# A change to a kernel

A Trainium2 kernel in Tile. Each change is traced through the code before it is run; then its result is given, and at the end why.

## The inputs

The reference program's inputs, by name, type and shape:

~~~text
x: float32 [3750, 256]
src: int32 [60000]
dst: int32 [60000]
edge_type_8: int32 [60000]
L0_gnn_conv_weights: float32 [8, 4, 256, 64]
L0_gnn_attn_l: float32 [8, 4, 64]
L0_gnn_attn_r: float32 [8, 4, 64]
L0_gnn_h_bias: float32 [256]
L0_ffn_attention_mask: float32 [8, 1, 1, 512]
L0_ffn_wr: float32 [256, 1]
L0_ffn_br: float32 [1]
L0_ffn_w1: float32 [256, 1024]
L0_ffn_b1: float32 [1024]
L0_ffn_w2: float32 [1024, 256]
L0_ffn_b2: float32 [256]
L1_gnn_W: float32 [256, 256]
L1_gnn_att_src: float32 [4, 64]
L1_gnn_att_dst: float32 [4, 64]
L1_gnn_bias: float32 [256]
L1_ffn_Wr: float32 [256, 8]
L1_ffn_br: float32 [8]
L1_ffn_W1: float32 [8, 256, 512]
L1_ffn_b1: float32 [8, 512]
L1_ffn_W2: float32 [8, 512, 256]
L1_ffn_b2: float32 [8, 256]
L1_ffn_gamma: float32 [256]
L1_ffn_beta: float32 [256]
L2_gnn_Wq: float32 [256, 256]
L2_gnn_bq: float32 [256]
L2_gnn_Wk: float32 [256, 256]
L2_gnn_bk: float32 [256]
L2_gnn_Wv: float32 [256, 256]
L2_gnn_bv: float32 [256]
L2_gnn_Wskip: float32 [256, 256]
L2_gnn_bskip: float32 [256]
L2_gnn_gamma: float32 [256]
L2_gnn_beta: float32 [256]
L2_ffn_gate_w: float32 [256, 8]
L2_ffn_gate_b: float32 [8]
L2_ffn_w1: float32 [8, 256, 1024]
L2_ffn_b1: float32 [8, 1024]
L2_ffn_w2: float32 [8, 1024, 256]
L2_ffn_b2: float32 [8, 256]
L3_gnn_W1: float32 [256, 256]
L3_gnn_b1: float32 [256]
L3_gnn_W2: float32 [256, 256]
L3_gnn_b2: float32 [256]
L3_gnn_a: float32 [1]
L3_ffn_gate_w: float32 [256, 16]
L3_ffn_gate_b: float32 [16]
L3_ffn_w1: float32 [16, 256, 512]
L3_ffn_b1: float32 [16, 512]
L3_ffn_w2: float32 [16, 512, 256]
L3_ffn_b2: float32 [16, 256]
L3_ffn_gamma: float32 [256]
L3_ffn_beta: float32 [256]
~~~

## The kernel

This version passes the check below. Parts that the changes do not touch are left out, as marked.

~~~python
from contextlib import ExitStack
import numpy as np
import concourse.bacc as bacc
import concourse.bass as bass
import concourse.tile as tile
from concourse import mybir
from concourse.bass import ds
from concourse.masks import make_identity
F32 = mybir.dt.float32
BF16 = mybir.dt.bfloat16
I32 = mybir.dt.int32
U32 = mybir.dt.uint32
AF = mybir.ActivationFunctionType
ALU = mybir.AluOpType
AX = mybir.AxisListType
ET = mybir.EngineType
PSUM = bass.MemoryType.PSUM
DRAM = bass.MemoryType.DRAM
P = 128
N = 3750
NT = 30
NLAST = N - (NT - 1) * P
NP = NT * P
D = 256
E = 60000
EP, EC = 125, 480
NCH = 560
NB, BP = 5, 112
GC = 7
RB = 112
TD = 17
NV = TD + 1
SPLIT = 5
JS = 5
NQ = NV + SPLIT + JS
NCB = NQ * NT
CAPS = (90, 38, 30, 25, 23, 21, 19, 18, 17, 16, 15, 15, 14, 14, 13, 13, 12,
        12, 12, 11, 11, 11, 11, 10, 10, 10, 10, 10, 10, 3)
TILE_OF = [t for t, n in enumerate(CAPS) for _ in range(n)]
# ... lines 40 to 43 left out
HS = NT // 2
BIG = 1.0e30
TINY = 1.0e-37
PAD_KEY = 4096
PAD_LOC = 1024.0
def flat(ap, pat="p a b -> p (a b)"):
    return ap.rearrange(pat)
class Gnn:
    AHEAD = 2
    def __init__(self, tc, ins, out):
        self.tc, self.nc, self.ins, self.out = tc, tc.nc, ins, out
# ... lines 55 to 60 left out
    def pools(self, stack, **spec):
        got = []
        for name, bufs in spec.items():
            if bufs < 0:
                got.append(stack.enter_context(self.tc.tile_pool(name=name, bufs=-bufs, space=PSUM)))
            else:
                got.append(stack.enter_context(self.tc.tile_pool(name=name, bufs=bufs)))
        return got
    def regs(self, row, engine, max_val):
        _, vals = self.nc.values_load_multi_w_load_instructions(
            row, engines=[engine], min_val=0, max_val=max_val,
            skip_runtime_bounds_check_because="bounded by how the row is built on chip")
        return vals
    def load_w(self, pool, w, name):
        t = pool.tile([P, w.shape[0] // P, w.shape[1]], F32, name=name)
        self.nc.sync.dma_start(t, w.rearrange("(c p) n -> p c n", p=P))
        return t
    def load_row(self, pool, v, name, parts=P):
        t = pool.tile([parts, v.shape[0]], F32, name=name)
        self.nc.sync.dma_start(t, v.partition_broadcast(parts))
        return t
    def ln_stats(self, pool, src, name):
        nc = self.nc
        mv = pool.tile([P, NT, 2], F32, name=name + "_mv")
        rstd = pool.tile([P, NT], F32, name=name + "_rstd")
        st = pool.tile([P, NT, 6], F32, name=name + "_st")
# ... lines 87 to 92 left out
    def row_stats(self, mv, st, src, t):
        self.nc.vector.bn_stats(st, src[:, t, :])
        self.nc.vector.bn_aggr(mv[:, t, :], st)
# ... lines 96 to 98 left out
    def x_stats(self):
        mv = self.kept([P, NT, 2], F32, "x_mv")
        rstd = self.kept([P, NT], F32, "x_rstd")
        return mv, rstd
    def normed(self, out, src, stats, t):
        mv, rstd = stats
        self.nc.vector.tensor_scalar(out, src[:, t, :], mv[:, t, 0:1], rstd[:, t:t + 1],
                                     op0=ALU.subtract, op1=ALU.mult)
    def transposed(self, out, src, pp):
        ps = pp.tile([P, 2, P], F32, name="xT_ps")
# ... lines 109 to 119 left out
    def scatter(self, table, idx, src, group):
        inst = self.nc.gpsimd.indirect_dma_start(
            out=table, out_offset=bass.IndirectOffsetOnAxis(ap=idx, axis=0), in_=src, in_offset=None)
        self.tc.declare_no_dep(inst.ins, group=group, reason="scatters to different rows")
        self.tc.add_to_no_dep_group(group, inst.ins)
# ... lines 125 to 130 left out
        self.dram = stack.enter_context(self.tc.tile_pool(name="dram", bufs=1, space=DRAM))
        c = self.const
        self.ident = c.tile([P, P], F32, name="ident")
        make_identity(nc, self.ident)
        self.iota = c.tile([P, P], F32, name="iota")
        nc.gpsimd.iota(self.iota, pattern=[[1, P]], base=0, channel_multiplier=0,
                       allow_small_or_imprecise_dtypes=True)
        self.iota_p = c.tile([P, 1], F32, name="iota_p")
        nc.gpsimd.iota(self.iota_p, pattern=[[0, 1]], base=0, channel_multiplier=1,
                       allow_small_or_imprecise_dtypes=True)
        self.eps = c.tile([P, 1], F32, name="eps")
# ... lines 142 to 144 left out
        self.before = c.tile([P, P], F32, name="before")
        nc.vector.tensor_scalar(self.before, self.iota, self.iota_p, None, op0=ALU.is_gt)
        self.after = c.tile([P, P], F32, name="after")
        nc.vector.tensor_scalar(self.after, self.iota, self.iota_p, None, op0=ALU.is_lt)
# ... lines 149 to 163 left out
        ps = pp.tile([P, 2, P], F32, name="bin_ps")
# ... lines 165 to 176 left out
        end = pool.tile([parts, nb], F32, name="bin_end")
# ... lines 178 to 187 left out
        nc.gpsimd.iota(ids, pattern=[[1, n]], base=0, channel_multiplier=0,
                       allow_small_or_imprecise_dtypes=True)
        acc = pool.tile([1, n], F32, name="ct_acc")
# ... lines 191 to 193 left out
        nc.vector.tensor_scalar(out, acc, float(top), None, op0=ALU.min)
    def counting_sort(self, keep, rec, key_op, nb, tab, name, pad_rec=None):
        nc = self.nc
        row = keep.tile([EP, EC], I32, name=name + "_row")
# ... lines 198 to 230 left out
                slot = pool.tile([EP, EC], I32, name="slot")
                nc.vector.tensor_copy(slot, pos)
                hi = pool.tile([EP, EC], I32, name="hi")
# ... lines 234 to 236 left out
        group = self.new_group()
# ... lines 238 to 242 left out
        lo = pool.tile(list(key.shape), I32, name=name + "_lo")
        nc.vector.tensor_scalar(lo, key, 127, None, op0=ALU.bitwise_and)
        hi = pool.tile(list(key.shape), I32, name=name + "_hi")
        nc.vector.tensor_scalar(hi, key, 12, None, op0=ALU.arith_shift_right)
        nc.vector.scalar_tensor_tensor(out, hi, PAD_LOC, lo, op0=ALU.mult, op1=ALU.add)
# ... lines 248 to 281 left out
    def block_places(self, tab):
        nc = self.nc
        self.put_dram = self.dram.tile([EP, 2, EC], I32, name="put_dram")
        with ExitStack() as st:
# ... lines 286 to 292 left out
            T, S = new("T"), new("S")
# ... lines 294 to 386 left out
        nc.gpsimd.iota(ids, pattern=[[bp, nb]], base=0, channel_multiplier=1,
                       allow_small_or_imprecise_dtypes=True)
        ge = pool.tile([bp, nb, NT], F32, name=nm + "ge")
# ... lines 390 to 400 left out
        first, last = got
        nc.vector.scalar_tensor_tensor(first, ids, float(P), first, op0=ALU.mult, op1=ALU.add)
        nc.vector.tensor_scalar(first, first, float(E), None, op0=ALU.min)
# ... lines 404 to 406 left out
        at = pool.tile([bp, nb], I32, name=nm + "first2")
        nc.vector.tensor_scalar(at, first, 2.0, None, op0=ALU.mult)
# ... lines 409 to 420 left out
        nc.vector.tensor_scalar(kT, kT, float(PAD_KEY), None, op0=ALU.add)
# ... lines 422 to 436 left out
                junk = work.tile([EP, EC], F32, name="junk")
# ... lines 438 to 465 left out
            g0 = pool.tile([P, NCH], I32, name="g0")
# ... lines 467 to 471 left out
            self.g0_dram = self.dram.tile([P, NCH], I32, name="g0_dram")
# ... lines 473 to 517 left out
    def segments(self, pool, pp, kT, dT):
        nc = self.nc
        S = 3 * P + 1
# ... lines 521 to 532 left out
        last = self.dram.tile([NCH + 1], F32, name="key_last")
# ... lines 534 to 547 left out
        for H in (4, 8):
            B = RB // H
# ... lines 550 to 571 left out
    def dst_onehot(self, pool, c0):
        nc = self.nc
        rows = pool.tile([P, GC * P], BF16, name="rows")
        nc.sync.dma_start(rows, self.dl_dram[c0 * P:(c0 + GC) * P].partition_broadcast(P))
        t = pool.tile([P, GC * P], F32, name="ohT")
        nc.vector.tensor_scalar(t, rows, self.iota_p, None, op0=ALU.is_equal)
        return t
    def heads(self, pool, H):
        nc, B = self.nc, RB // H
# ... lines 581 to 589 left out
        same = pool.tile([RB, RB], F32, name="hd_same")
        nc.vector.tensor_scalar(same, hr, hc, None, op0=ALU.is_equal)
# ... lines 592 to 596 left out
    def attention(self, acc, table, idx, row, W, H, select, logits, with_max=False):
        nc = self.nc
        B, DH = RB // H, D // H
        C = 2 * B + 1
        S = 3 * P + 1
# ... lines 602 to 614 left out
                        gt = gp.tile([P, GC, wide], F32, name="gt")
# ... lines 616 to 669 left out
                    less = sp.tile([RB, H], F32, name="less")
# ... lines 671 to 674 left out
                    fac = sp.tile([P, H], F32, name="fac")
# ... lines 676 to 683 left out
        nc, DH = self.nc, D // H
        for i, gt in enumerate(gts):
# ... lines 686 to 706 left out
    def sum_to_nodes(self, acc, table, idx, loc, ct, width, finish, G=5, bufs=3):
# ... lines 708 to 715 left out
                    gt = gp.tile([P, G, width], F32, name="gt")
# ... lines 717 to 729 left out
        nc, ins = self.nc, self.ins
        R, H, DH = 8, 4, 64
        RH = R * H
# ... lines 733 to 752 left out
                xn = xp.tile([P, D], F32, name="xn")
                self.normed(xn, self.x, stats, t)
                xT = xp.tile([P, 2, P], F32, name="xT")
# ... lines 756 to 772 left out
        nc, R, H = self.nc, 8, 4
        self.feat = self.dram.tile([NP * R, D + H], F32, name="l0_feat")
        self.er_dram = self.dram.tile([P, NT * R * H], F32, name="l0_er_dram")
        with ExitStack() as st:
            pool, = self.pools(st, l0er=1)
            er = pool.tile([P, NT, R * H], F32, name="l0_er")
            def beside():
                self.over = self.edges.tile([EP, 1], F32, name="over")
                self.chunks_by_dst(tab, CAPS)
                self.block_places(tab)
# ... lines 783 to 785 left out
        nc, ins = self.nc, self.ins
        R, H, DH = 8, 4, 64
        RH = R * H
        feat = self.feat
# ... lines 790 to 794 left out
                er = tp.tile([P, NT, RH], F32, name="l0_er")
                nc.sync.dma_start(flat(er), self.er_dram)
                g0 = tp.tile([P, NCH], I32, name="g0")
                nc.sync.dma_start(g0, self.g0_dram)
                typ = tp.tile([P, NCH], I32, name="typ")
                nc.vector.tensor_scalar(typ, g0, 7, None, op0=ALU.bitwise_and)
                toh = tp.tile([P, NCH, R], F32, name="toh")
                nc.vector.tensor_tensor(toh, typ.unsqueeze(2).to_broadcast([P, NCH, R]),
                                        self.iota[:, :R].unsqueeze(1).to_broadcast([P, NCH, R]), ALU.is_equal)
                def select(c, tiles):
                    ohT = self.dst_onehot(ohp, c)
                    ps = pp.tile([P, GC, RH], F32, name="er_ps")
                    for j in range(GC):
                        nc.tensor.matmul(ps[:, j, :], ohT[:, j * P:(j + 1) * P],
                                         flat(er[:, ds(tiles[j], 1), :]), start=True, stop=True)
                    return c, ps
                def logits(out, gt, sel):
                    c, ps = sel
                    s = wp.tile([P, GC, R, H], F32, name="sel")
                    nc.vector.tensor_tensor(s, ps.rearrange("p g (r h) -> p g r h", r=R),
                                            toh[:, c:c + GC].unsqueeze(3).to_broadcast([P, GC, R, H]), ALU.mult)
                    l = wp.tile([P, GC, H], F32, name="l")
                    nc.vector.tensor_reduce(l, s.rearrange("p g r h -> p g h r"), AX.X, ALU.add)
                    nc.vector.tensor_tensor(l, l, gt[:, :, D:D + H], ALU.add)
                    nc.vector.scalar_tensor_tensor(out, l, 0.2, l, op0=ALU.mult, op1=ALU.max)
# ... lines 820 to 973 left out
                    def select(c, tiles):
                        ohT = self.dst_onehot(ohp, c)
                        ps = pp.tile([P, GC, H], F32, name="ad_ps")
                        for j in range(GC):
                            nc.tensor.matmul(ps[:, j, :], ohT[:, j * P:(j + 1) * P],
                                             node[:, ds(tiles[j], 1), :H].rearrange("p a h -> p (a h)"),
                                             start=True, stop=True)
                        return ps
                    def logits(out, gt, ps):
                        l = wp.tile([P, GC, H], F32, name="l")
                        nc.vector.tensor_tensor(l, ps, gt[:, :, D:D + H], ALU.add)
                        nc.vector.scalar_tensor_tensor(out, l, 0.2, l, op0=ALU.mult, op1=ALU.max)
# ... lines 986 to 1015 left out
    def l1_ffn(self):
        nc, ins = self.nc, self.ins
        X, F, T = 8, 512, 3
# ... lines 1019 to 1158 left out
                    def select(c, tiles):
                        ohT = self.dst_onehot(ohp, c)
                        ps = pp.tile([P, GC + 1, D], F32, name="q_ps")
                        for j in range(GC):
                            nc.tensor.matmul(ps[:, j, :], ohT[:, j * P:(j + 1) * P],
                                             flat(q[:, ds(tiles[j], 1), :]), start=True, stop=True)
                        return ps
                    def logits(out, gt, ps):
                        k = gt[:, :, D:]
                        nc.vector.tensor_tensor(k, k, ps[:, :GC], ALU.mult)
                        nc.vector.tensor_reduce(out, k.rearrange("p g (h d) -> p g h d", h=H), AX.X, ALU.add)
# ... lines 1170 to 1327 left out
    def l2_ffn(self, entry):
        nc, ins = self.nc, self.ins
        X, F = 8, 1024
# ... lines 1331 to 1333 left out
        ROWS = CCH * P
        with ExitStack() as st:
# ... lines 1336 to 1363 left out
            with ExitStack() as st2:
                ep, xp, pp, tp = self.pools(st2, f2e=2, f2w=2, f2p=-2, f2tp=-2)
                half = ROWS // 2
                for x in range(X):
                    w1 = self.load_w(ep, ins["L2_ffn_w1"][x], "f2_w1")
                    w2 = self.load_w(ep, ins["L2_ffn_w2"][x], "f2_w2")
                    b1 = ep.tile([P, FC], F32, name="f2_b1")
                    nc.sync.dma_start(b1, ins["L2_ffn_b1"][x].rearrange("(c p) -> p c", p=P))
                    b2 = self.load_row(ep, ins["L2_ffn_b2"][x], "f2_b2")
                    xT = xp.tile([P, 2, ROWS], F32, name="xT")
# ... lines 1374 to 1377 left out
                    hT = xp.tile([P, FC, ROWS], F32, name="hT")
                    for f in range(FC):
                        for q in range(2):
# ... lines 1381 to 1384 left out
                            nc.scalar.activation(hT[:, f, q * half:(q + 1) * half], ps, AF.Relu,
                                                 bias=b1[:, f:f + 1], scale=1.0)
                    for c in range(CCH):
# ... lines 1388 to 1390 left out
                        nc.vector.tensor_tensor(y, ps, b2, ALU.add)
                        r0 = x * ROWS + c * P
                        nc.sync.dma_start(ytab[r0:r0 + P], y)
            with ExitStack() as st2:
                cp, wp = self.pools(st2, f2c=1, f2o=2)
                G, FMAX = 5, 3.4028234663852886e38
                fill = {}
                for v in (0.0, 1e4, -1e4):
                    fill[v] = cp.tile([P, G, D], F32, name=f"fill{len(fill)}")
                    nc.vector.memset(fill[v], v)
                for t0 in range(0, NT, G):
                    y = wp.tile([P, G, D], F32, name="yg")
                    for j in range(G):
                        self.gather(y[:, j, :], ytab, back[:, t0 + j:t0 + j + 1])
                    nc.vector.tensor_tensor(y, y, wt[:, t0:t0 + G].unsqueeze(2).to_broadcast([P, G, D]), ALU.mult)
                    bad = wp.tile([P, G, D], F32, name="bad", bufs=3)
                    nc.vector.tensor_tensor(bad, y, y, ALU.not_equal)
                    nc.vector.copy_predicated(y, bad.bitcast(I32), fill[0.0])
                    for op, lim, v in ((ALU.is_gt, FMAX, 1e4), (ALU.is_lt, -FMAX, -1e4)):
                        bad = wp.tile([P, G, D], F32, name="bad", bufs=3)
# ... lines 1411 to 1416 stand in the diff
        with ExitStack() as outer:
            keep, = self.pools(outer, l3=1)
            self.load_by_src(keep)
            stats = self.ln_stats(keep, self.x, "l3")
            a = self.load_row(keep, ins["L3_gnn_a"], "l3_a")
            inv = {}
            W = D + 1
            acc = keep.tile([P, NT + 1, W], F32, name="l3_accu")
            def ones(gt, c0, g):
                nc.scalar.copy(gt[:, :, D], self.ones[:, :g])
            def inverse(name):
                r = keep.tile([P, NT], F32, name="l3_" + name)
                has = keep.tile([P, NT], F32, name="l3_has" + name)
                nc.vector.tensor_scalar(has, acc[:, :NT, D], 0.0, None, op0=ALU.is_gt)
                nc.vector.tensor_scalar(r, acc[:, :NT, D], 1.0, None, op0=ALU.max)
                nc.vector.reciprocal(r, r)
# ... lines 1433 to 1482 left out
    def l3_ffn(self, entry):
        nc, ins = self.nc, self.ins
        X, F, K = 16, 512, 2
# ... lines 1486 to 1488 left out
        with ExitStack() as st:
# ... lines 1490 to 1589 left out
            T = 3
            wp, pp = self.pools(st, f3o=3, f3op=-3)
            for t0 in range(0, NT, T):
                y = wp.tile([P, T, D], F32, name="f3_yall")
                nc.sync.dma_start(y, xtab[t0 * P:(t0 + T) * P].rearrange("(t p) d -> p t d", p=P))
                mv, rstd = wp.tile([P, T, 2], F32, name="f3_ymv"), wp.tile([P, T], F32, name="f3_yr")
                for t in range(t0, t0 + T):
# ... lines 1597 to 1607 left out
                    bn = wp.tile([P, 6], F32, name="bn")
                    self.row_stats(mv, bn, y, t - t0)
                self.inverse_std(rstd, mv)
                for t in range(t0, t0 + T):
                    row, x = y[:, t - t0, :], self.x[:, t, :]
                    nc.vector.scalar_tensor_tensor(row, row, mv[:, t - t0, 0:1], gamma, op0=ALU.subtract, op1=ALU.mult)
                    nc.vector.scalar_tensor_tensor(x, row, rstd[:, t - t0:t - t0 + 1], x, op0=ALU.mult, op1=ALU.add)
                self.store(t0, t0 + T)
class Regular(Gnn):
    AHEAD = 3
    behind = None
    def dst_onehot(self, pool, c0):
        nc = self.nc
        rows = pool.tile([P, GC * P], BF16, name="rows")
        nc.sync.dma_start(rows, self.dl_dram[c0 * P:(c0 + GC) * P].partition_broadcast(P))
        t = pool.tile([P, GC * P], F32, name="ohT", bufs=2)
        nc.scalar.activation(t, rows, AF.Abs, bias=self.iota_p, scale=-1.0)
        nc.scalar.activation(t, t, AF.Relu, bias=self.ones[:, 0:1], scale=-1.0)
        return t
    def onehot(self, wp, c):
        nc = self.nc
        oh = wp.tile([P, GC, P], F32, name="oh")
        for j in range(GC):
            nc.scalar.activation(oh[:, j, :], self.iota, AF.Abs, bias=self.dloc[:, c + j:c + j + 1],
# ... lines 1632 to 1647 stand in the diff
            st.enter_context(self.tc.manual_schedule(engines={ET.DVE, ET.PE, ET.Activation, ET.Pool}))
            gts, sel, weights, batch = {}, {}, {}, {}
            def joins(k):
                return k > 0 and TILE_OF[k] == TILE_OF[k - 1]
            def starts(k):
                return k == len(TILE_OF) or k % B == 0 or not joins(k)
            def fetch(g):
                gts[g] = gp.tile([P, GC, wide], F32, name="gt")
                for j in range(GC):
                    k = g * GC + j
                    self.gather(gts[g][:, j, :row], table, idx[:, k:k + 1])
            def choose(g):
                sel[g] = select(g * GC, TILE_OF[g * GC:(g + 1) * GC])
            def make_logits(g):
                if g % NG == 0:
                    c0 = g * GC
# ... lines 1664 to 1666 left out
                    seg = sp.tile([RB, S], F32, name="seg_b")
# ... lines 1668 to 1692 left out
            def softmax_2(batch):
# ... lines 1694 to 1709 left out
                if joins(batch["c0"]):
                    al = sp.tile([RB, 1], F32, name="al")
                    nc.vector.scalar_tensor_tensor(al, xs[:, B:B + 1], mc[:, 0:1], ends[:, 2 * C:2 * C + 1],
                                                   op0=ALU.subtract, op1=ALU.mult)
                    nc.scalar.activation(al, al, AF.Exp)
                prev = sp.tile([RB, 1], F32, name="prev")
                nc.vector.tensor_copy(prev, mc[:, P - 1:])
                m = None
                if with_max:
                    nc.tensor.transpose(m_ps, mc, self.ident[:RB, :RB])
                    m = wp.tile([P, B, H], F32, name="m")
                    nc.vector.tensor_tensor(m, m_ps.rearrange("p (h b) -> p b h", h=H),
                                            self.is_last[:, batch["c0"]:batch["c0"] + B].unsqueeze(2)
                                            .to_broadcast([P, B, H]), ALU.mult)
                weights[batch["c0"] // B] = dict(w=w, m=m, al=al, ends=ends, bank=bank)
            def scale_rows(g):
                s, j0, gt = weights[g // NG], g % NG * GC, gts[g]
                wj = s["w"][:, j0:j0 + GC, :]
                rows = gt[:, :, :D].rearrange("p g (h d) -> p g h d", h=H)
                nc.vector.tensor_tensor(rows, rows, wj.unsqueeze(3).to_broadcast([P, GC, H, DH]), ALU.mult)
                nc.scalar.copy(gt[:, :, D:D + H], wj)
# ... lines 1731 to 1737 stand in the diff
                for j in range(GC):
                    k = g * GC + j
                    if starts(k):
                        if len(ready) == SUMS:
                            add()
# ... lines 1743 to 1749 stand in the diff
                nc.vector.tensor_scalar(at, self.iota[:RB], ends[:, 2 * C + 1:], None, op0=ALU.is_equal)
                less = sp.tile([RB, H], F32, name="less")
                nc.vector.scalar_tensor_tensor(less, sh, s["al"], sh, op0=ALU.mult, op1=ALU.subtract)
# ... lines 1753 to 1768 stand in the diff
                if g + 1 < ALL:
                    fetch(g + 1)
                new = g % NG == 0 and NG <= g < ALL + NG
# ... lines 1772 to 1774 left out
                if g < ALL:
                    make_logits(g)
                if g + 1 < ALL:
# ... lines 1778 to 1783 stand in the diff
                    k = g - NG
                    oh = self.onehot(wp, k * GC)
                    s = weights[k // NG]
                    first = k % NG == 0 and joins(k * GC)
                    if first:
                        f_ps = factor(s)
                    scale_rows(k)
                    while ready:
                        add()
                    if first:
# ... lines 1794 to 1799 stand in the diff
        nc = self.nc
        self.blocks = self.dram.tile([P * NCB, 1], I32, name="blocks")
        with ExitStack() as st:
            with ExitStack() as st2:
                wp, = self.pools(st2, none=1)
                none = wp.tile([P, NCB], I32, name="none")
                nc.gpsimd.memset(none, P)
# ... lines 1807 to 1830 stand in the diff
        got = pool.tile([P, K], I32, name="db_got")
        nc.sync.dma_start(got, self.blocks.rearrange("(p k) a -> p (k a)", p=P)[:, :K])
        part = pool.tile([P, K], I32, name="db_part")
        loc = [pool.tile([P, K], BF16, name=f"db_loc{i}") for i in range(2)]
        nc.vector.tensor_scalar(part, got, 255, None, op0=ALU.bitwise_and)
        nc.vector.tensor_copy(loc[0], part)
        nc.vector.tensor_scalar(part, got, 8, None, op0=ALU.arith_shift_right)
        nc.vector.tensor_scalar(part, part, 127, None, op0=ALU.bitwise_and)
# ... lines 1839 to 1844 stand in the diff
                ohs = []
                for q in sets:
                    k = q * NT + h * HS
                    pair = []
                    for i in range(2):
                        oh = wp.tile([P, P, HS], BF16, name=f"db_oh{i}")
                        nc.vector.tensor_tensor(oh, ids, loc[i][:, k:k + HS].unsqueeze(1)
# ... lines 1852 to 1869 stand in the diff
        with ExitStack() as outer:
            keep, sp, gp, wp, xp, pp, tp, ep = self.pools(outer, l3=1, l3s=4, l3g=5, l3w=2, l3x=2, l3p=-2, l3tp=-1,
                                                          l3ep=-2)
            stats = self.ln_stats(keep, self.x, "l3")
            a = self.load_row(keep, ins["L3_gnn_a"], "l3_a")
            w = [self.load_w(keep, ins[f"L3_gnn_W{i}"], f"l3_W{i}") for i in (1, 2)]
            bias = [self.load_row(keep, ins[f"L3_gnn_b{i}"], f"l3_b{i}") for i in (1, 2)]
            idx = dict(x=self.srci[:, SP0:], m=keep.tile([P, JS * NT], I32, name="l3_idxm"))
            loc = dict(x=self.dloc[:, SP0:], m=keep.tile([P, JS * NT], F32, name="l3_locm"))
            with ExitStack() as st:
                pool, = self.pools(st, l3i=1)
                got = pool.tile([P, JS * NT], I32, name="l3_got")
                nc.scalar.dma_start(got, self.blocks.rearrange("(p k) a -> p (k a)", p=P)[:, NCB - JS * NT:])
                part = pool.tile([P, JS * NT], I32, name="l3_part")
                nc.vector.tensor_scalar(part, got, 255, None, op0=ALU.bitwise_and)
                nc.vector.tensor_copy(loc["m"], part)
                nc.vector.tensor_scalar(part, got, 8, None, op0=ALU.arith_shift_right)
                nc.vector.tensor_scalar(idx["m"], part, -float(TD * P), 0.0, op0=ALU.add, op1=ALU.max)
            two, third = {}, {}
            for n, k in (("x", NT), ("m", TD)):
                two[n] = keep.tile([P, k, 2, D], BF16, name="l3_two" + n)
                third[n] = keep.tile([P, k, D + 2], BF16, name="l3_third" + n)
                nc.vector.memset(third[n][:, :, D:], 1.0)
            def split(n, t, v):
                hm, lo = two[n][:, t], third[n][:, t, :D]
# ... lines 1895 to 1899 left out
            def sums(n, blocks, table, cols):
                rows = []
                for c in range(0, len(cols), G):
                    some = cols[c:c + G]
                    gt = gp.tile([P, G, D + 1], F32, name="gt")
# ... lines 1905 to 1983 left out
            def last(t, v):
                nc.vector.tensor_tensor(v, v, bias[1], ALU.add)
                xn = xp.tile([P, D], F32, name="xn")
                self.normed(xn, self.x, stats, t)
                nc.vector.tensor_tensor(v, v, xn, ALU.add)
                prelu(v)
                nc.vector.tensor_tensor(self.x[:, t, :], self.x[:, t, :], v, ALU.add)
                self.enter(entry, t, xp, ep)
# ... lines 1992 to 2029 left out
~~~

## The check

Each version is built for the chip and then run in the instruction-level simulator with its race detector on. The run must end, and the outputs must be finite and agree with the reference within bounds. A version can fail by a data race, a semaphore race, a deadlock, NaN or inf, wrong values, a read of memory that it has not written, or a refusal by the build. The simulator fills memory that was never written with NaN and refuses most reads of bytes that still belong to an earlier tile. Tile gives a tile its slot at its first write; tiles of one tag take their slots in the order in which the code first writes them, while other ready work may be reordered; a deadlock over slots is found when the kernel is built. The race detector takes semaphore waits and drains, with what follows from them, as order. Queue order serves between TensorE's matmuls and transposes, except in the row-tile case below; on another engine it does not order a compute instruction's write after an earlier compute instruction's read, whatever the distance. It also counts as data races, when nothing orders them, two engines on one PSUM bank and 32-partition quadrant, reads included; two matmuls from different row tiles of one tiling mode into one bank and quadrant; and two Pool instructions in which different Q7 cores both read or both write the same 16 partitions, the cores being counted from each operand's start partition. A wait on an engine's compute instruction covers its earlier compute instructions. Most reads of SBUF or PSUM bytes last written under another tensor's name are refused, padding included.

## Change 1, to the kernel above

~~~diff
--- before.py
+++ after.py
@@ -1411,6 +1411,9 @@
                         nc.vector.tensor_scalar(bad, y, lim, None, op0=op)
                         nc.vector.copy_predicated(y, bad.bitcast(I32), fill[v])
                     nc.vector.tensor_tensor(self.x[:, t0:t0 + G, :], self.x[:, t0:t0 + G, :], y, ALU.add)
+                    self.beside_l2_sums()
+    def beside_l2_sums(self):
+        pass
     def l3_gnn(self, entry):
         nc, ins = self.nc, self.ins
         xtab, mtab = (self.dram.tile([NP, D], F32, name="l3_" + n) for n in ("xt", "m"))
@@ -1632,16 +1635,18 @@
                                  scale=-1.0)
         nc.scalar.activation(flat(oh), flat(oh), AF.Relu, bias=self.ones[:, 0:1], scale=-1.0)
         return oh
-    def attention(self, acc, table, idx, row, W, H, select, logits, with_max=False):
+    def attention(self, acc, table, idx, row, W, H, select, logits, with_max=False, bufs=None, sums_bufs=None,
+                  done=None, steps=lambda n: None):
         nc = self.nc
         B, DH = RB // H, D // H
         C = 2 * B + 1
         S = 3 * P + 1
         NG = B // GC
-        SUMS = 4 if H == 4 else 2
+        SUMS = sums_bufs or (4 if H == 4 else 2)
         wide = max(row, W)
         with ExitStack() as st:
-            cp, gp, wp, sp, pt, pg = self.pools(st, at=1, atg=9 if H == 4 else 5, atw=2, ats=2, atp=-2, atsum=-SUMS)
+            cp, gp, wp, sp, pt, pg = self.pools(st, at=1, atg=bufs or (9 if H == 4 else 5), atw=2, ats=2,
+                                                  atp=-2, atsum=-SUMS)
             same, sb, sh = self.heads(cp, H)
             prev = sp.tile([RB, 1], F32, name="prev")
             nc.vector.memset(prev, 0.0)
@@ -1731,7 +1736,7 @@
                 if s["m"] is not None:
                     nc.scalar.copy(gt[:, :, D + H:D + 2 * H], s["m"][:, j0:j0 + GC, :])
                     nc.scalar.copy(gt[:, :, D + 2 * H], self.is_last[:, g * GC:(g + 1) * GC])
-            open_, ready = None, []
+            open_, ready, ring = None, [], None
             def sums(g, oh):
                 nonlocal open_
                 gt = gts.pop(g)
@@ -1743,7 +1748,7 @@
                         open_ = k, pg.tile([P, W], F32, name="sum_ps")
                     nc.tensor.matmul(open_[1], oh[:, j, :], gt[:, j, :W], start=starts(k), stop=starts(k + 1))
                     if starts(k + 1):
-                        ready.append(open_)
+                        ready.append((*open_, k + 1))
             def factor(s):
                 ends, f_ps = s["ends"], s["bank"][:, 2 * P - H:2 * P]
                 at = sp.tile([RB, P], F32, name="at_row")
@@ -1753,16 +1758,24 @@
                 nc.tensor.matmul(f_ps, at, less, start=True, stop=True)
                 return f_ps
             def add():
-                k, ps = ready.pop(0)
+                nonlocal ring
+                k, ps, end = ready.pop(0)
                 t = TILE_OF[k]
-                if not joins(k):
-                    nc.scalar.copy(acc[:, t, :], ps)
-                    return
-                fac = weights[k // B]["fac"]
-                for lo, n in ((0, D), (D, H)):
-                    a = acc[:, t, lo:lo + n].rearrange("p (h d) -> p h d", h=H)
-                    nc.vector.tensor_tensor(a, a, fac.unsqueeze(2).to_broadcast([P, H, n // H]), ALU.mult)
-                nc.vector.tensor_tensor(acc[:, t, :], acc[:, t, :], ps, ALU.add)
+                last = end == len(TILE_OF) or not joins(end)
+                if joins(k):
+                    out = acc[:, t, :] if done is None else ring
+                    fac = weights[k // B]["fac"]
+                    for lo, n in ((0, D), (D, H)):
+                        a = out[:, lo:lo + n].rearrange("p (h d) -> p h d", h=H)
+                        nc.vector.tensor_tensor(a, a, fac.unsqueeze(2).to_broadcast([P, H, n // H]), ALU.mult)
+                    nc.vector.tensor_tensor(out, out, ps, ALU.add)
+                elif done is None or not last:
+                    out = ring = acc[:, t, :] if done is None else wp.tile([P, W], F32, name="ring")
+                    nc.scalar.copy(out, ps)
+                else:
+                    out = ps
+                if done is not None and last:
+                    done(t, out)
             fetch(0)
             choose(0)
             for g in range(-(-ALL // NG) * NG + NG + 1):
@@ -1778,6 +1791,7 @@
                     choose(g + 1)
                 elif g + 1 == ALL and self.behind is not None:
                     self.behind()
+                steps(0)
                 if new:
                     softmax_2(full)
                 if NG <= g < ALL + NG:
@@ -1794,6 +1808,7 @@
                         s["fac"] = fac = sp.tile([P, H], F32, name="fac")
                         nc.vector.tensor_scalar(fac, f_ps, 1.0, None, op0=ALU.add)
                     sums(k, oh)
+                steps(1)
                 while g >= ALL + NG and ready:
                     add()
     def l01(self):
@@ -1807,24 +1822,206 @@
                 nc.sync.dma_start(self.blocks.rearrange("(p k) a -> p (k a)", p=P), none)
             pool, = self.pools(st, put=1)
             group = self.new_group()
-            def beside(gnn, c0, c1):
-                put = pool.tile([EP, 2, c1 - c0], I32, name=f"put{c0}")
-                self.behind = lambda: nc.vector.memset(put, 0)
-                gnn()
-                nc.gpsimd.dma_start(put, self.put_dram[:, :, c0:c1])
-                for c in range(c1 - c0):
-                    self.scatter(self.blocks, put[:, 0, c:c + 1], put[:, 1, c:c + 1], group)
-            beside(self.l0_gnn, 0, 320)
-            self.l0_ffn()
-            beside(self.l1_gnn, 320, EC)
+            def put(c0, c1):
+                rows = pool.tile([EP, 2, 320], I32, name="put")[:, :, :c1 - c0]
+                self.behind = lambda: nc.vector.memset(rows, 0)
+                def issue():
+                    nc.gpsimd.dma_start(rows, self.put_dram[:, :, c0:c1])
+                    for c in range(c1 - c0):
+                        self.scatter(self.blocks, rows[:, 0, c:c + 1], rows[:, 1, c:c + 1], group)
+                return issue
+            self.l0(put(0, 320))
+            issue = put(320, EC)
+            self.l1_gnn()
+            issue()
             self.l1_ffn()
             self.behind = None
+    def l0(self, behind):
+        nc, ins = self.nc, self.ins
+        R, H, DH = 8, 4, 64
+        RH = R * H
+        KEEP, T, FC = N // 2 - 1, 2, 8
+        HALF = NT * P // 2
+        ydram = self.dram.tile([NP, D], F32, name="f0_y")
+        with ExitStack() as st:
+            fp, = self.pools(st, f0=1)
+            row = fp.tile([P, NP], F32, name="f0_row")
+            col = fp.tile([P, NT], F32, name="f0_col")
+            rank = fp.tile([P, NT, 4], F32, name="f0_rank")
+            nc.vector.memset(rank, 0.0)
+            less = fp.tile([P, NT], F32, name="f0_less")
+            nc.vector.memset(less, 0.0)
+            junk = fp.tile([P, P], F32, name="f0_junk")
+            ge = fp.tile([P, HALF], BF16, name="f0_ge")
+            one = fp.tile([P, 1], BF16, name="f0_one")
+            nc.vector.memset(one, 1.0)
+            mv, rstd = fp.tile([P, NT, 2], F32, name="f0_mv"), fp.tile([P, NT], F32, name="f0_rstd")
+            xmv, _ = self.x_stats()
+            wp, hp, pp = self.pools(st, f0w=2, f0h=1, f0p=-1)
+            hbank, ybank, ebank = (pp.tile([P, 512], F32, name=n) for n in ("f0_hb", "f0_yb", "f0_eb"))
+            with ExitStack() as st2:
+                tp, ap, ohp = self.pools(st2, l0t=1, l0a=2, l0oh=self.AHEAD)
+                er = tp.tile([P, NT, RH], F32, name="l0_er")
+                nc.sync.dma_start(flat(er), self.er_dram)
+                g0 = tp.tile([P, NCH], I32, name="g0")
+                nc.sync.dma_start(g0, self.g0_dram)
+                w1 = self.load_w(fp, ins["L0_ffn_w1"], "f0_w1")
+                w2 = self.load_w(fp, ins["L0_ffn_w2"], "f0_w2")
+                b1 = fp.tile([P, FC], F32, name="f0_b1")
+                nc.sync.dma_start(b1, ins["L0_ffn_b1"].rearrange("(c p) -> p c", p=P))
+                b2 = self.load_row(fp, ins["L0_ffn_b2"], "f0_b2")
+                wr = self.load_w(fp, ins["L0_ffn_wr"], "f0_wr")
+                br = self.load_row(fp, ins["L0_ffn_br"], "f0_br")
+                hb = self.load_row(fp, ins["L0_gnn_h_bias"], "l0_hb")
+                wrb = fp.tile([P, 2, P], F32, name="f0_wrb")
+                nc.vector.tensor_copy(wrb, wr.to_broadcast([P, 2, P]))
+                toh = tp.tile([P, NCH, R], BF16, name="toh")
+                with ExitStack() as st3:
+                    typ = self.pools(st3, l0ty=1)[0].tile([P, NCH], I32, name="typ")
+                    nc.vector.tensor_scalar(typ, g0, 7, None, op0=ALU.bitwise_and)
+                    nc.vector.tensor_tensor(toh, typ.unsqueeze(2).to_broadcast([P, NCH, R]),
+                                            self.iota[:, :R].unsqueeze(1).to_broadcast([P, NCH, R]), ALU.is_equal)
+                def select(c, tiles):
+                    ohT = self.dst_onehot(ohp, c)
+                    ps = ebank[:, c // GC % 2 * 256:][:, :GC * RH].rearrange("p (g r) -> p g r", g=GC)
+                    for j in range(GC):
+                        nc.tensor.matmul(ps[:, j, :], ohT[:, j * P:(j + 1) * P], flat(er[:, ds(tiles[j], 1), :]),
+                                         start=True, stop=True)
+                    return c, ps
+                def logits(out, gt, sel):
+                    c, ps = sel
+                    s = ap.tile([P, GC, R, H], F32, name="sel")
+                    nc.vector.tensor_tensor(s, ps.rearrange("p g (r h) -> p g r h", r=R),
+                                            toh[:, c:c + GC].unsqueeze(3).to_broadcast([P, GC, R, H]), ALU.mult)
+                    l = ap.tile([P, GC, H], F32, name="l")
+                    nc.vector.tensor_reduce(l, s.rearrange("p g r h -> p g h r"), AX.X, ALU.add)
+                    nc.vector.tensor_tensor(l, l, gt[:, :, D:D + H], ALU.add)
+                    nc.vector.scalar_tensor_tensor(out, l, 0.2, l, op0=ALU.mult, op1=ALU.max)
+                nodes, products = [], []
+                def done(t, sums):
+                    rd = wp.tile([P, H], F32, name="rd")
+                    nc.vector.tensor_scalar(rd, sums[:, D:], TINY, None, op0=ALU.max)
+                    nc.vector.reciprocal(rd, rd)
+                    y = wp.tile([P, D], F32, name="fin", bufs=1)
+                    nc.vector.tensor_tensor(y.rearrange("p (h d) -> p h d", h=H),
+                                            sums[:, :D].rearrange("p (h d) -> p h d", h=H),
+                                            rd.unsqueeze(2).to_broadcast([P, H, DH]), ALU.mult)
+                    x = self.x[:, t, :]
+                    nc.vector.tensor_tensor(x, x, hb, ALU.add)
+                    nc.vector.tensor_tensor(x, x, y, ALU.add)
+                    bn = wp.tile([P, 6], F32, name="bn")
+                    self.row_stats(mv, bn, self.x, t)
+                    if t % T == T - 1:
+                        two = slice(t + 1 - T, t + 1)
+                        nc.scalar.activation(rstd[:, two], mv[:, two, 1], AF.Sqrt, bias=self.eps, scale=1.0)
+                        nodes.append((norm, t + 1 - T))
+                def norm(t0):
+                    nc.vector.reciprocal(rstd[:, t0:t0 + T], rstd[:, t0:t0 + T])
+                    xT = wp.tile([P, 2, T * P], F32, name="xT")
+                    for i in range(T):
+                        xn = wp.tile([P, D], F32, name="xn")
+                        self.normed(xn, self.x, (mv, rstd), t0 + i)
+                        nc.vector.tensor_tensor(self.x[:, t0 + i, :], self.x[:, t0 + i, :], xn, ALU.add)
+                        nodes.append((turn, t0 + i, xn, xT))
+                    for i in range(T):
+                        nodes.append((weigh, t0 + i, xT))
+                    for i in range(T):
+                        nodes.append((compare, t0 + i))
+                def turn(t, xn, xT):
+                    ps = ybank[:, D:].rearrange("p (c n) -> p c n", c=2)
+                    for c in range(2):
+                        nc.tensor.transpose(ps[:, c, :], xn[:, c * P:(c + 1) * P], self.ident)
+                    nc.scalar.copy(xT[:, :, t % T * P:(t % T + 1) * P], ps)
+                    if t % T == T - 1:
+                        hT = hp.tile([P, FC, T * P], F32, name="hT")
+                        products.extend((hidden, xT, hT, f) for f in range(FC))
+                        products.extend((outer, t + 1 - T + i, hT, c) for i in range(T) for c in range(2))
+                def weigh(t, xT):
+                    ps, own = ybank[:, D:D + P], row[:, t * P:(t + 1) * P]
+                    for c in range(2):
+                        nc.tensor.matmul(ps, wrb[:, c, :], xT[:, c, t % T * P:(t % T + 1) * P],
+                                         start=(c == 0), stop=(c == 1))
+                    nc.vector.tensor_scalar(own, ps, br, None, op0=ALU.add)
+                    if t == NT - 1:
+                        nc.vector.memset(row[:, N:], -3.0e38)
+                def compare(t):
+                    own, w = row[:, t * P:(t + 1) * P], col[:, t:t + 1]
+                    nc.vector.tensor_tensor(junk, own, self.ident, ALU.mult)
+                    nc.vector.tensor_reduce(w, junk, AX.X, ALU.add)
+                    nc.vector.tensor_scalar(junk, own, w, None, op0=ALU.is_gt, op1=ALU.add,
+                                            accum_out=rank[:, t, 0:1])
+                    nc.vector.scalar_tensor_tensor(junk, own, w, self.after, op0=ALU.is_equal, op1=ALU.mult,
+                                                   accum_out=rank[:, t, 1:2])
+                    for i, lo in enumerate(range(0, t * P, HALF)):
+                        hi = min(lo + HALF, t * P)
+                        nc.vector.tensor_scalar(ge[:, :hi - lo], row[:, lo:hi], w, None, op0=ALU.is_ge,
+                                                op1=ALU.add, accum_out=rank[:, t, 2 + i:3 + i])
+                        a, b = lo // P, hi // P
+                        ps = ebank[:, 2 * GC * RH + 32:2 * GC * RH + 32 + b - a]
+                        for u in range(a, b):
+                            nc.tensor.matmul(ps[:, u - a:u - a + 1], ge[:, (u - a) * P:(u - a + 1) * P], one,
+                                             start=True, stop=True)
+                        nc.vector.tensor_tensor(less[:, a:b], less[:, a:b], ps, ALU.add)
+                def hidden(xT, hT, f):
+                    ps = hbank[:, f % 2 * T * P:(f % 2 + 1) * T * P]
+                    for c in range(2):
+                        nc.tensor.matmul(ps, w1[:, c, f * P:(f + 1) * P], xT[:, c, :], start=(c == 0), stop=(c == 1))
+                    nc.scalar.activation(hT[:, f, :], ps, AF.Gelu_apprx_tanh, bias=b1[:, f:f + 1], scale=1.0)
+                def outer(t, hT, c):
+                    ps = ybank[:, :D]
+                    for f in range(c * FC // 2, (c + 1) * FC // 2):
+                        nc.tensor.matmul(ps, hT[:, f, t % T * P:(t % T + 1) * P], w2[:, f, :],
+                                         start=(f == 0), stop=(f == FC - 1))
+                    if c:
+                        y = wp.tile([P, D], F32, name="y")
+                        nc.vector.tensor_tensor(y, ps, b2, ALU.add)
+                        nc.sync.dma_start(ydram[t * P:(t + 1) * P], y)
+                def do(queue):
+                    f, *args = queue.pop(0)
+                    f(*args)
+                def steps(n):
+                    if nodes and (n or nodes[0][0] is not compare):
+                        do(nodes)
+                    for _ in range(1 + n):
+                        if products:
+                            do(products)
+                self.attention(None, self.feat, g0, D + H, D + H, H, select, logits, bufs=8, sums_bufs=3,
+                               done=done, steps=steps)
+            behind()
+            while nodes or products:
+                if nodes:
+                    do(nodes)
+                for _ in range(2):
+                    if products:
+                        do(products)
+            r = fp.tile([P, NT], F32, name="f0_r")
+            nc.vector.tensor_reduce(r, rank, AX.X, ALU.add)
+            later = fp.tile([P, NT], F32, name="f0_later")
+            nc.vector.tensor_scalar(later, self.iota[:, :NT], -float(P), float(P * (NT - 1)), op0=ALU.mult, op1=ALU.add)
+            nc.vector.tensor_tensor(later, later, less, ALU.subtract)
+            nc.vector.tensor_tensor(r, r, later, ALU.add)
+            wm = fp.tile([P, NT], F32, name="f0_wm")
+            nc.vector.scalar_tensor_tensor(wm, r, float(KEEP), col, op0=ALU.is_lt, op1=ALU.mult)
+            G = 3
+            gp, = self.pools(st, f0g=3)
+            for t0 in range(0, NT, G):
+                y = gp.tile([P, G, D], F32, name="f0_got")
+                nc.sync.dma_start(y, ydram[t0 * P:(t0 + G) * P].rearrange("(t p) d -> p t d", p=P))
+                for t in range(t0, t0 + G):
+                    nc.vector.scalar_tensor_tensor(self.x[:, t, :], y[:, t - t0, :], wm[:, t:t + 1], self.x[:, t, :],
+                                                   op0=ALU.mult, op1=ALU.add)
+                    bn = wp.tile([P, 6], F32, name="bn")
+                    self.row_stats(xmv, bn, self.x, t)
     def l2_ffn(self, entry):
         with ExitStack() as st:
-            pools = self.pools(st, dbk=1, dbw=2, dbp=-1)
+            self.work = self.dense_blocks(*self.pools(st, dbk=1, dbw=2, dbo=3, dbp=-1))
             super().l2_ffn(entry)
-            self.dense_blocks(*pools)
-    def dense_blocks(self, pool, wp, pp):
+            for _ in self.work:
+                pass
+    def beside_l2_sums(self):
+        for _ in range(2 * NV // (NT // 5)):
+            next(self.work, None)
+    def dense_blocks(self, pool, wp, op, pp):
         nc = self.nc
         self.adT, self.ad = (self.dram.tile([NV, P, NT * P], BF16, name=n) for n in ("adT", "ad"))
         K = (NV + SPLIT) * NT
@@ -1839,6 +2036,21 @@
         nc.vector.tensor_copy(loc[1], part)
         ids = pool.tile([P, P, HS], BF16, name="db_ids")
         nc.vector.tensor_copy(ids, self.iota.unsqueeze(2).to_broadcast([P, P, HS]))
+        ident = pool.tile([P, P], BF16, name="db_ident")
+        nc.vector.tensor_copy(ident, self.ident)
+        def half(out, name, products):
+            row = op.tile([P, HS, P], BF16, name="db_row" + name)
+            for b in range(0, HS, 4):
+                n = min(4, HS - b)
+                ps = pp.tile([P, 4, P], F32, name="db_ps" + name)
+                for j in range(n):
+                    some = products(b + j)
+                    for i, (lhsT, rhs) in enumerate(some):
+                        nc.tensor.matmul(ps[:, j, :], lhsT, rhs, start=(i == 0), stop=(i == len(some) - 1))
+                nc.scalar.copy(row[:, b:b + n, :], ps[:, :n, :])
+            nc.sync.dma_start(out, flat(row))
+            return row
+        last = None
         for v in range(NV):
             sets = (2 * v, 2 * v + 1) if v < SPLIT else (v + SPLIT,)
             for h in range(2):
@@ -1852,18 +2064,13 @@
                                                 .to_broadcast([P, P, HS]), ALU.is_equal)
                         pair.append(oh)
                     ohs.append(pair)
-                for i, (out, name) in enumerate(((self.adT, "T"), (self.ad, ""))):
-                    row = wp.tile([P, HS, P], BF16, name="db_row" + name)
-                    for b in range(0, HS, 4):
-                        n = min(4, HS - b)
-                        ps = pp.tile([P, 4, P], F32, name="db_ps" + name)
-                        for j in range(n):
-                            for q, pair in enumerate(ohs):
-                                nc.tensor.matmul(ps[:, j, :], pair[i][:, :, b + j], pair[1 - i][:, :, b + j],
-                                                 start=(q == 0), stop=(q == len(ohs) - 1))
-                        copy = nc.vector.tensor_copy if i else nc.scalar.copy
-                        copy(row[:, b:b + n, :], ps[:, :n, :])
-                    nc.sync.dma_start(out[v, :, h * HS * P:(h + 1) * HS * P], flat(row))
+                at = slice(h * HS * P, (h + 1) * HS * P)
+                row = half(self.adT[v, :, at], "T", lambda b: [(pair[0][:, :, b], pair[1][:, :, b]) for pair in ohs])
+                if last is not None:
+                    last()
+                last = lambda row=row, v=v, at=at: half(self.ad[v, :, at], "", lambda b: [(row[:, b, :], ident)])
+                yield
+        last()
     def l3_gnn(self, entry):
         nc, ins = self.nc, self.ins
         G = 5
~~~

### Trace

1. Hunks, in order.
- `beside_l2_sums` hook, called after each of the l2 output groups.
- `attention` gains `bufs`, `sums_bufs`, `done`, `steps`; pools `atg` and `atsum` change size.
- `ready` carries an end index; `add` may sum into a `ring` tile of `wp` and calls `done(t, out)`.
- `steps(0)` and `steps(1)` are inserted in every trip.
- `l01` uses one `put` tag for both scatters.
- New `l0`: pools f0, f0w=2, f0h=1, f0p=-1 with banks `hbank`, `ybank`, `ebank`; queues `nodes` and `products`.
- `dense_blocks` becomes a generator; `ad` is now a transpose of `row` by a bf16 identity matmul, rows in `dbo`=3.

2. PSUM count in `l0`. Three tiles of 512 fp32 are 2048 bytes each, so 3 banks. `atsum` is 3 and `atp` is 2 for one tag. The sum is 8. The old layer used 4 sum banks, so one bank moved. This closes if `atp` has one tag; its tile lines are left out.

3. Written-bits in `ybank`. `outer(t, hT, 0)` starts the group and `outer(t, hT, 1)` continues it with `start=False`. `turn` and `weigh` start in the same bank. The Trainium skill's PSUM page says a first matmul clears the bits of the whole bank on its quadrants. Can one fall between the halves? That depends on the queue order, which needs a run by hand.

4. Queue rates. `steps(0)` runs one node unless it is `compare`, and one product. `steps(1)` runs one node and two products. One pair of tiles makes seven nodes: norm, turn, turn, weigh, weigh, compare, compare; and 12 products. That is 4 trips per pair at a continuous load.

5. Arrival of pairs. Cumulative `CAPS` at the end of each pair: 128, 183, 227, 264, 297, 327, 355, 381, 405, 428, 450, 471, 491, 511, 524. A tile that ends in trip q of `sums`, the last trip apart, gets `done` at k=q+1 through `while ready: add()`, before `steps(1)`. With GC=7 the pushes of `norm` for the first 14 pairs come at k = 19, 27, 33, 38, 43, 47, 51, 55, 58, 62, 65, 68, 71, 73. Splits at multiples of B=28 do not call `done`, since `last` is false there. Late pairs arrive every 2 or 3 trips, faster than 4.

6. First trip: the norm of k=19 runs in its `steps(1)`, the turns at 20, the weighs at 21, the compares in `steps(1)` of 22 and 23. Products: h0,h1 / h2 / h3,h4 / h5 / h6,h7 / first half of outer / second half and the next first half / last half at `steps(0)` of 24. Only a compare runs between halves, and it writes `ebank`. No clear happens here.

7. Middle trips. The pair of 43 ends its nodes in `steps(1)` of 47. The pair of 47 then has norm in `steps(0)` of 48, the second turn in `steps(0)` of 49, its last compare in `steps(1)` of 51. The same period follows: pair 51 starts at 52, pair 55 at 56, pair 58 at 60, pair 62 at 64, pair 65 at 68, pair 68 at 72. In this phase only `norm` falls between the halves of the first tile, and both halves of the second run in one call. The suspicion of step 3 closes for these trips.

8. Late trips. At k=71 the queue before `steps(1)` is [compare, norm68, norm71]: two norms wait together. `steps(0)` of 72 pops norm68, which writes two `xn` and appends its turns behind norm71. `steps(1)` of 72 pops norm71, before either turn of pair 68. norm71 runs `xn = wp.tile([P, D], F32, name="xn")` twice more.

9. Slots of `xn`. `wp` has f0w=2, so the tag has two slots. norm68 (t0=22) holds both until `nc.tensor.transpose(ps[:, c, :], xn[...])` in `turn(22)` and `turn(23)`. The first `normed` of norm71 (t0=24) needs the slot of tile 22, so this VectorE write waits for `turn(22)`, which is written later, in `steps(0)` of 73. Does another engine's freedom save it? TensorE may run ahead of VectorE, so the dependencies of `turn(22)` decide.

10. What `turn(22)` waits for. After norm71 in the same `steps(1)` of 72, products are the two halves of `outer` for the pair's second tile (t=21). Its second half ends in `nc.vector.tensor_tensor(y, ps, b2, ALU.add)`, a VectorE read of `ybank[:, :D]`. `turn(22)` then writes `ybank[:, D:]`, the same tensor and bank, on all quadrants. The PSUM page asks for engines to be kept apart by bank and quadrant, so the transpose has to follow that read, and Tile orders such pairs by bank.

11. VectorE order. `manual_schedule(engines={ET.DVE, ET.PE, ET.Activation, ET.Pool})` keeps VectorE and TensorE in written order, so the `y` add stays behind norm71's `xn` write. The chain is: `xn` of tile 24 waits for the transposes of tile 22; these wait for the `y` add of tile 21; that stands behind the `xn` write. It closes on itself.

12. Does an unseen constant move it? The trip uses only k, `CAPS` and GC. At k=72 g is 76; no `choose` or `make_logits` is needed in the cycle. The norm of 71 arrives before norm68 runs at 72 in any case. Lines 40 to 43 may pad `TILE_OF` at its end, which leaves the ends up to 511 alone.

13. Remaining places.
- If both norms could run, pair 68 would have its second turn in `steps(1)` of 73, and a turn of pair 71 would fall between the halves of an outer, the clear of step 3. It comes after the cycle.
- `ebank` regions: 2·224=448 fp32 used by the two halves at offsets 0 and 256, the last ending at 480; `compare` starts at 480 and uses at most 15 columns. No overlap.
- `rank` and `less` are zeroed; `row[:, N:]` is set after the last `weigh`; `ge` holds 0 or 1, exact in bf16.
- `ring` is copied from PSUM before any joined add; a batch start inside a tile keeps the same `ring`.
- `ad`: the product of `row[:, b, :]` and identity gives the transpose, with small counts exact in bf16. `last` reads `row` one generation later, within three slots.

14. Forecast: the cycle over the two `xn` slots, `ybank` and VectorE order is on the fixed schedule and is found when the kernel is built, ahead of any wrong sum. A deadlock is expected.

Verdict before the run: it deadlocks (chance of passing: 12 in 100).

### Result

The version deadlocked.

~~~text
DeadlockException: Deadlock detected!
Tile f0_got_77899 (needed by I-77900, InstDMACopy from kernel.py::2009) is waiting for a slot of tag 'f0_got' (without tag= or offset=, a tile's tag is its name) of pool 'f0g' (bufs=3); all of that tag's slots are held by f0_got_77857, f0_got_77871, f0_got_77885.
Tile xn_76264 (needed by I-76265, InstTensorScalarPtr from kernel.py::105) is waiting for a slot of tag 'xn' (without tag= or offset=, a tile's tag is its name) of pool 'f0w' (bufs=2); all of that tag's slots are held by xn_76197, xn_76200.
If the tiles on a line above must be live at the same time, raise bufs= for their tag or give some of them another tag.
  line 2219, in kernel: with tile.TileContext(nc) as tc, ExitStack() as stack:
~~~

## Trying a fix

Steps 8 to 11 found this fault: the message's two held `xn` slots of `f0w` match tiles 22 and 23, and the waiting `xn` matches tile 24. The `f0_got` line likely follows, since VectorE empties those slots. Inserting each pair's nodes ahead of waiting `norm` entries restores the period of step 7.

~~~diff
--- before.py
+++ after.py
@@ -1923,9 +1923,9 @@
                         self.normed(xn, self.x, (mv, rstd), t0 + i)
                         nc.vector.tensor_tensor(self.x[:, t0 + i, :], self.x[:, t0 + i, :], xn, ALU.add)
-                        nodes.append((turn, t0 + i, xn, xT))
+                        nodes.insert(i, (turn, t0 + i, xn, xT))
                     for i in range(T):
-                        nodes.append((weigh, t0 + i, xT))
+                        nodes.insert(T + i, (weigh, t0 + i, xT))
                     for i in range(T):
-                        nodes.append((compare, t0 + i))
+                        nodes.insert(2 * T + i, (compare, t0 + i))
                 def turn(t, xn, xT):
                     ps = ybank[:, D:].rearrange("p (c n) -> p c n", c=2)
~~~

Both turns of a pair now precede the next `norm`, so two `xn` slots suffice. Backlogged pairs start every 4 trips, at 68, 72 and 76, and only `norm` or `compare` falls between the halves of an `outer`. The loop's last k is a multiple of NG=4, so the final drain likely starts with products paired and clears no open group. A bare increase of `bufs`, large enough that both norms could run, would have exposed step 13's clear. A fault hidden later in the build or in the run remains the main risk. Chance of passing: 72 in 100.

The patched version passed the check.

The pass confirms that putting a pair's nodes ahead of a waiting `norm` removes the build's deadlock; it was simulated, not run on a chip. The patch cures the fault and keeps both queues and all buffer counts. It gives up only running a waiting `norm` before the earlier pair's turns. That the drain starts with paired products rests partly on left-out lines. `ybank` still depends on queue order, and raising `bufs` alone was not tried.

## Why change 1 failed

The deciding rule is that a slot is held until the readers of its tile are done, while `manual_schedule` keeps the written order on VectorE and TensorE. The first half shows in the build's message, the second in the code. The change brings in the queue `nodes`, which can put a second `norm` ahead of the first one's turns. The lines of `l0_ffn`, whose work it takes over, are left out.

On a chip. The build stops while the instructions are being ordered, so no program exists and nothing reaches a chip.

The trace in hindsight. The forecast was right, by the real cause. Steps 8 and 9 decided it, and steps 10 and 11 closed the cycle. Their link through `ybank` is a recount from the code, since the message names slots and not the chain. Step 12 allows padding of `TILE_OF` only at its end, and step 2 assumed one `atp` tag; both rest on left-out lines.

The second fault of step 13, a turn clearing `ybank` bits between the halves of `outer`, was not run. By recount, with more `xn` slots and the old queue order, `turn(24)` would fall between the halves of tile 23. In the patched version `outer` still shares `ybank` with the turns. By recount the restored order lets only `norm` or `compare` fall between two halves, and the pass agrees with that.

To carry over. When work is queued by hand under a fixed engine order, run the queue at the densest arrivals and check whether a second producer can be popped before the first one's consumers, where a tag has slots for only one producer's tiles. It deadlocks if those consumers need work that the fixed order puts behind the second producer on its engine, as the `y` add is here.
